# A change to a kernel

A Trainium2 kernel in raw Bass. Each change is traced through the code before it is run; then its result is given, and at the end why.

## The inputs

From the reference program:

~~~python
kernel_name = 'mk_cond_seq_d2_seqx_r4_d72e26'
~~~

The reference program's inputs, by name, type and shape:

~~~text
x: float32 [32, 256, 256]
cond_2048: float32 [32, 512]
mask_BxS_ff1: float32 [32, 256]
mask_BxS_ik0: int32 [32, 256]
L0_cond_norm_w: float32 [256]
L0_cond_norm_b: float32 [256]
L0_cond_q_w: float32 [256, 256]
L0_cond_q_b: float32 [256]
L0_cond_k_w: float32 [256, 256]
L0_cond_k_b: float32 [256]
L0_cond_v_w: float32 [256, 256]
L0_cond_v_b: float32 [256]
L0_cond_emb_w: float32 [512, 512]
L0_cond_emb_b: float32 [512]
L0_cond_sb_norm_w: float32 [256]
L0_cond_sb_norm_b: float32 [256]
L0_cond_out_w: float32 [256, 256]
L0_cond_out_b: float32 [256]
L1_cond_norm_scale: float32 [256]
L1_cond_norm_bias: float32 [256]
L1_cond_Wq: float32 [256, 256]
L1_cond_bq: float32 [256]
L1_cond_Wk: float32 [256, 256]
L1_cond_bk: float32 [256]
L1_cond_Wv: float32 [256, 256]
L1_cond_bv: float32 [256]
L1_cond_film_emb_W: float32 [512, 512]
L1_cond_film_emb_b: float32 [512]
L1_cond_film_norm_scale: float32 [256]
L1_cond_film_norm_bias: float32 [256]
L1_cond_film_out_W: float32 [256, 256]
L1_cond_film_out_b: float32 [256]
~~~

## The kernel

This version passes the check below. Parts that the changes do not touch are left out, as marked.

~~~python
from contextlib import ExitStack
import numpy as np
import concourse.bass as bass
from concourse import mybir
F32 = mybir.dt.float32
F32R = mybir.dt.float32r
I32 = mybir.dt.int32
ALU = mybir.AluOpType
ACT = mybir.ActivationFunctionType
AX = mybir.AxisListType
B = 32
T = 256
D = 256
H = 16
DH = 16
E = 512
EPS = 1e-5
NEG = -1.0e30
# ... lines 19 to 25 stand in the diff
EARLY = {(B + 1, 6): 0, (B + 2, 4): 1}
def ok(n):
    return 0 <= n < B
def landed(n, ring, copies=1):
    return 16 * copies * (n // ring + 1)
def stage(t, i, lag):
    s = 8 * t + i - lag
    return s // 8, s % 8
def kernel_body(nc, x, cond, mask_f, mask_i, weights, emb, cols, rows, ident_d, diag_d, fill, out):
    md = nc.dram_tensor("mask_parts", (B, 2, T), F32, kind="Internal").ap()
    nd = nc.dram_tensor("key_mask", (B, T), F32, kind="Internal").ap()
    yd = nc.dram_tensor("y_normed", (B, 128, 2, D), F32, kind="Internal").ap()
    with ExitStack() as ctx:
        def sb(name, shape, dt=F32, scope=ctx):
            return scope.enter_context(nc.sbuf_tensor("sb_" + name, shape, dt))
        def sem(name):
            return ctx.enter_context(nc.semaphore(name))
        psT = [ctx.enter_context(nc.psum_tensor(f"psT{i}", [128, 1024], F32)) for i in range(2)]
        psMM = ctx.enter_context(nc.psum_tensor("psM", [128, 1024], F32))
        psM = [psMM[:, 512 * i:512 * i + 512] for i in range(2)]
        psY = ctx.enter_context(nc.psum_tensor("psY", [128, 512], F32))
        psX = ctx.enter_context(nc.psum_tensor("psX", [128, 512], F32))
        Woh = [sb(f"Woh{l}", [128, 2, D]) for l in range(2)]
        Wol = [sb(f"Wol{l}", [128, 2, D]) for l in range(2)]
        W0h, W0l = sb("W0h", [128, 3, 2, D]), sb("W0l", [128, 3, 2, D])
        W1h, W1l = sb("W1h", [128, 3, 2, D]), sb("W1l", [128, 3, 2, D])
        with ExitStack() as first:
            heads_of = [[sb(f"{c}s{i}", [128, 8, T], scope=first) for c in "QK"] for i in range(RING)]
            Qs, Ks = ([pair[w] for pair in heads_of] for w in range(2))
        later = [sb(f"v{i}", [128, 2, T]) for i in range(8 * RING)]
        Vp = [sb(f"Vp{i}", [128, 2, H, 17]) for i in range(RING)]
        ident = sb("ident", [128, 128])
        xt = [sb(f"xt{i}", [128, 2, D]) for i in range(2)]
        xn = sb("xn", [128, 2, D])
        xT = sb("xT", [128, 2, T])
        xT2 = sb("xT2", [128, 2, T])
        qp = [sb(f"qp{i}", [128, 2, 2, T]) for i in range(2)]
        yT = [sb(f"yT{i}", [128, 4, T]) for i in range(2)]
# ... lines 64 to 74 left out
        mv = sb("mv", [128, 4, 2])
        ve = sb("ve", [128, 4])
        rs = sb("rs", [128, 4])
# ... lines 78 to 80 left out
        xT1 = [xT[:, :, :], xT2[:, :, :]]
# ... lines 82 to 96 left out
        xTl = [sb(f"xTl{i}", [128, 2, T]) for i in range(2)]
# ... lines 98 to 101 left out
        last = [sb(f"w{i}", [128, 2, T]) for i in range(8)]
        with ExitStack() as first:
# ... lines 104 to 106 left out
            cond_sb = sb("cond", [B, 2 * D], scope=first)
            tc = sb("tc", [128, 4, B], scope=first)
            fr, ones = (sb(n, [32, 2, T], scope=first) for n in ("fr", "ones"))
            sc = sb("sc", [128, 2, 2, B], scope=first)
            ev = sb("ev", [128, 2, 4, B], scope=first)
            mrow, mr2, mr3, keep = (sb(f"m{i}", [B, T], scope=first) for i in range(4))
            irow = sb("irow", [B, T], I32, scope=first)
            mp = sb("mp", [B, 2, T], scope=first)
        own = [sb(f"u{i}", [128, 2, T]) for i in range(13)]
        W = [[w[:, n, :, :] for n in range(3)] + [Wo[l][:, :, :]] for l, w in enumerate((W0, W1))]
        units = [u[:, :, :] for u in own + later + last]
        def unit():
            return units.pop(0)
        y0 = [unit() for _ in range(3)]
        xr = [unit() for _ in range(3)]
        xb = [unit() for _ in range(2)]
        ub, th = ([[unit() for _ in range(2)], None] for _ in range(2))
        hb = [[unit(), None], None]
        x1 = [unit() for _ in range(7)]
        hb[0][1] = unit()
        hh, hl = ([[unit() for _ in range(2)], None] for _ in range(2))
        kr = [unit() for _ in range(2)]
        km, ke, ken = (unit() for _ in range(3))
        tq, vk, kn, qe, yn = ([unit() for _ in range(2)] for _ in range(5))
        ub[1], th[1], hb[1], hh[1], hl[1] = ([unit() for _ in range(2)] for _ in range(5))
        ob = unit()
        R = [psT[0][:, 0:512], psT[0][:, 512:1024], psT[1][:, 0:512], psT[1][:, 512:1024],
             psM[0][:, :], psM[1][:, :], psY[:, :], psX[:, :]]
# ... lines 135 to 140 stand in the diff
        s_w0, s_w1 = sem("s_w0"), sem("s_w1")
        s_lw = [sem(f"s_lw{i}") for i in range(3)]
        s_qm, s_qf, s_hi, s_lo = (sem(f"s_{n}") for n in ("qm", "qf", "hi", "lo"))
        s_in = [[sem(f"s_{c}in{i}") for i in range(RING)] for c in "qk"]
        s_vm, s_v = sem("s_vm"), sem("s_v")
        s_sm, s_mx, s_cx, s_ct, s_cs = (sem(f"s_{n}") for n in ("sm", "mx", "cx", "ct", "cs"))
        s_cin = [sem(f"s_cin{i}") for i in range(2)]
        s_sT, s_ex, s_pv, s_ye, s_yt, s_yd, s_yr, s_y = (
            sem(f"s_{n}") for n in ("sT", "ex", "pv", "ye", "yt", "yd", "yr", "y"))
# ... lines 150 to 156 stand in the diff
        e_kr = [sem(f"e_kr{i}") for i in range(2)]
        e_out = sem("e_out")
        (e_f0, e_f1, e_o0, e_o1, e_tr, e_k, e_q, e_v, e_kt, e_qt, e_kv, e_y) = (
            sem(f"e_{n}") for n in ("f0", "f1", "o0", "o1", "tr", "k", "q", "v", "kt", "qt", "kv", "y"))
        (e_u0, e_u1, e_t0, e_t1, e_xn, e_xT, e_ke, e_kn, e_vk, e_qe, e_yn) = (
            sem(f"e_{n}") for n in ("u0", "u1", "t0", "t1", "xn", "xT", "ke", "kn", "vk", "qe", "yn"))
        (e_h0, e_h1, e_x1, e_st0, e_st1, e_xl, e_dq, e_mk, e_mq, e_bd, e_ken, e_yd, e_ob) = (
            sem(f"e_{n}") for n in ("h0", "h1", "x1", "st0", "st1", "xl", "dq", "mk", "mq", "bd", "ken", "yd",
                                    "ob"))
        e_xb, e_xo, e_rs0, e_rs1, e_qs = (sem(f"e_{n}") for n in ("xb", "xo", "rs0", "rs1", "qs"))
        e_hh0, e_hh1, e_hl0, e_hl1, e_kd, e_kb, s_wo = (
            sem(n) for n in ("e_hh0", "e_hh1", "e_hl0", "e_hl1", "e_kd", "e_kb", "s_wo"))
        e_hh, e_hl = (e_hh0, e_hh1), (e_hl0, e_hl1)
        e_f, e_u, e_t, e_h, e_o = (e_f0, e_f1), (e_u0, e_u1), (e_t0, e_t1), (e_h0, e_h1), (e_o0, e_o1)
        e_st, e_rs = (e_st0, e_st1), (e_rs0, e_rs1)
        block = ctx.enter_context(nc.Block())
        def freed(eng, t):
            if 1 <= t <= 4:
                eng.wait_ge(s_sT, 8 * (B - 4 + t))
            if t == 4:
                eng.wait_ge(s_pv, 4 * B)
        @block.sync
        def _(sp):
            def xload(n):
                sp.dma_start(xt[n % 2][:, :, :], x[n].rearrange("(k p) d -> p k d", p=128)).then_inc(s_x[n % 2], 16)
            def filled(i):
                for w, tile in enumerate((Qs[i], Ks[i])):
                    sp.dma_start(tile[3:128:4, :, :], ones[:, w:w + 1, :].to_broadcast([32, 8, T])).then_inc(p_fill, 16)
            xload(0)
            sp.dma_start(ident[:, :], ident_d).then_inc(s_ld[0], 16)
            sp.dma_start(mrow[:, :], mask_f).then_inc(s_ld[0], 16)
            sp.dma_start(irow[:, :], mask_i).then_inc(s_ld[0], 16)
            sp.dma_start(fr[:, :, :], fill).then_inc(s_ld[0], 16)
            sp.dma_start(col[:, :, :], cols).then_inc(s_ld[1], 16)
            for n in range(2):
                sp.dma_start(W0[:, n, :, :], weights[:, 0, n]).then_inc(s_lw[n], 16)
# ... lines 193 to 204 stand in the diff
            def others():
                sp.dma_start(W1[:, :, :, :], weights[:, 1, 0:3]).then_inc(s_ld[3], 16)
                sp.dma_start(diag[:, :], diag_d).then_inc(s_ld[3], 16)
                sp.dma_start(rb[:, 1:5, :], rows[1:5].rearrange("(a r) n -> a r n", a=1).to_broadcast([128, 4, D]))\
                    .then_inc(s_ld[3], 16)
                for l in range(2):
                    sp.dma_start(Wo[l][:, :, :], weights[:, l, 3]).then_inc(s_ld[3], 16)
                sp.wait_ge(p_mneg, 3)
                sp.dma_start(nd, mr3[:, :]).then_inc(s_md, 16)
            def parts(n, w):
                sp.wait_ge(s_lo, 2 * n + w + 1)
                if n >= RING:
                    sp.wait_ge(s_sT, 8 * (n - RING) + 8)
                dst, b = (Qs, Ks)[w][n % RING], s_in[w][n % RING]
                for r, part in enumerate(((0, 1, 0), (0, 0, 1))[w]):
                    sp.dma_start(dst[r:128:4, :, :], qp[w][:, part, :, :]).then_inc(b, 16)
                if w:
                    for o in range(2):
                        sp.dma_start(dst[64 * o + 7:64 * o + 64:32, :, :],
                                     md[n].rearrange("c (a t) -> c a t", a=1).to_broadcast([2, 8, T])).then_inc(b, 16)
                else:
                    sp.dma_start(dst[SHIFTS, :, :], zero[:, :]).then_inc(b, 16)
# ... lines 227 to 241 left out
            def second(t):
# ... lines 243 to 246 left out
                if ok(t - 1):
# ... lines 248 to 250 left out
                    sp.dma_start(kr[n % 2][:, 0, :], nd[n:n + 1, :].to_broadcast([128, T])).then_inc(e_kr[n % 2], 16)
# ... lines 252 to 255 left out
            for t in range(TURNS):
                if ok(t + 2):
                    sp.wait_ge(s_xn, t + 1)
# ... lines 259 to 261 left out
                if t < RING:
                    sp.wait_ge(p_fill, 32 * t + 32)
# ... lines 264 to 279 left out
                for i in range(8):
                    if (t, i) in EARLY:
                        second(EARLY[t, i])
            for t in range(len(EARLY), ROUNDS):
                second(t)
            sp.wait_ge(e_out, 16 * B)
        @block.gpsimd
        def _(g):
            g.memset(ph[:, :], -0.5).then_inc(p_pool, 1)
            g.wait_ge(p_pool, 1)
            g.memset(c64[:, :], 1.0 / 64).then_inc(p_pool, 1)
            g.memset(zero[:, :], 0.0).then_inc(p_pool, 1)
            def xnorm(n):
                g.wait_ge(s_st, 4 * n + 4)
                if n >= 1:
                    g.wait_ge(s_xn, n)
                k = slice(0, 2)
                g.tensor_scalar(ve[:, k], mv[:, k, 1], EPS, None, ALU.add).then_inc(s_rs, 1)
# ... lines 298 to 303 stand in the diff
                for k in range(2):
                    ins = g.tensor_scalar(xn[:, k, :], xt[n % 2][:, k, :], nm[:, k:k + 1], rs[:, k:k + 1],
                                          ALU.add, ALU.mult)
                ins.then_inc(s_xn, 1)
            def ynorm(n):
                g.wait_ge(s_yd, 8 * n + 8)
                if n >= 1:
                    g.wait_ge(s_y, n)
                k = slice(2, 4)
                g.tensor_scalar(ve[:, k], mv[:, k, 1], EPS, None, ALU.add).then_inc(s_yr, 1)
                g.wait_ge(s_yr, 3 * n + 1)
                g.tensor_tensor(rs[:, k], ve[:, k], ph[:, :], ALU.pow).then_inc(s_yr, 1)
                g.tensor_scalar(nm[:, k], mv[:, k, 0], -1.0, 0.0, ALU.mult, ALU.add).then_inc(s_yr, 1)
                g.wait_ge(s_yr, 3 * n + 3)
                if n >= 2:
                    g.wait_ge(s_yo[n % 2], landed(n - 2, 2))
                for k in range(2):
                    ins = g.tensor_scalar(Yn[n % 2][:, k, :], yr[:, k, :], nm[:, 2 + k:3 + k], rs[:, 2 + k:3 + k],
                                          ALU.add, ALU.mult)
                ins.then_inc(s_y, 1)
            def split(n, w):
                g.wait_ge(s_qf, 2 * n + w + 1)
                g.tensor_scalar(qp[w][:, 0, :, :].bitcast(F32R), qp[w][:, 1, :, :], 1.0, 0.0, ALU.mult, ALU.add)\
                    .then_inc(s_hi, 1)
                g.wait_ge(s_hi, 2 * n + w + 1)
                g.tensor_tensor(qp[w][:, 1, :, :].bitcast(F32R), qp[w][:, 1, :, :], qp[w][:, 0, :, :], ALU.subtract)\
                    .then_inc(s_lo, 1)
            def csplit(n):
# ... lines 332 to 336 left out
                g.tensor_scalar(hi.bitcast(F32R), c, 1.0, 0.0, ALU.mult, ALU.add).then_inc(s_cx, 1)
                g.wait_ge(s_cx, 2 * n + 1)
                g.tensor_tensor(lo.bitcast(F32R), c, hi, ALU.subtract).then_inc(s_cx, 1)
# ... lines 340 to 345 left out
            def xb_(n):
                if n == 0:
                    g.wait_ge(s_ld[3], 16 * LOADS[3])
# ... lines 349 to 352 left out
            def rs_(n, l, used):
# ... lines 354 to 357 left out
                g.tensor_scalar(ve[:, k], mv[:, k, 1], EPS, None, ALU.add).then_inc(e_rs[l], 1)
                g.wait_ge(e_rs[l], 4 * n + 1)
                g.tensor_tensor(rs[:, k], ve[:, k], ph[:, :], ALU.pow).then_inc(e_rs[l], 1)
                g.wait_ge(e_rs[l], 4 * n + 2)
                g.tensor_tensor(ve[:, k], mv[:, k, 0], rs[:, k], ALU.mult).then_inc(e_rs[l], 1)
                g.wait_ge(e_rs[l], 4 * n + 3)
                g.tensor_scalar(nm[:, k], ve[:, k], -1.0, None, ALU.mult).then_inc(e_rs[l], 1)
# ... lines 365 to 367 left out
            def kb_(n):
# ... lines 369 to 373 left out
                g.tensor_tensor(kb[:, 1, :], bq[:, 4:6], kb[:, 0, :], ALU.subtract).then_inc(e_kb, 1)
            def ken_(n):
# ... lines 376 to 378 left out
                for i in range(2):
                    ins = g.tensor_scalar(ken[:, i, :], ke[:, i, :], kd2[:, i:i + 1], 1.0, ALU.mult, ALU.mult)
                ins.then_inc(e_ken, 1)
            def hl_(n):
# ... lines 383 to 385 left out
                g.tensor_tensor(hl[1][n % 2].bitcast(F32R), hb[1][n % 2], hh[1][n % 2], ALU.subtract).then_inc(e_hl1, 1)
            def qs_(n):
                g.wait_ge(e_mq, n + 1)
                q4 = tq[n % 2].rearrange("p k (h d) -> p (k h) d", d=DH)
                g.tensor_tensor(q4, q4, qm[:, :].rearrange("p (h a) -> p h a", a=1).to_broadcast([128, 2 * H, DH]),
# ... lines 391 to 427 left out
        def _(a):
            a.wait_ge(s_ld[0], 16 * LOADS[0])
            a.activation(ones[:, :, :].bitcast(F32R), fr[:, :, :], ACT.Identity)
            a.wait_ge(p_pe, 1)
            for k, dst in enumerate((mT, kT)):
                ins = a.activation(dst[:, :, :], psX[:, 2 * B * k:2 * B * k + 2 * B].rearrange("p (k b) -> p k b", k=2),
                                   ACT.Identity)
            ins.then_inc(p_act, 1)
            a.wait_ge(p_act, 1)
            def exps(t, i):
                n, g = stage(t, i, LAG_S)
                if ok(n):
                    G = 8 * n + g
                    a.wait_ge(s_sT, G + 1)
                    if G >= 4:
                        a.wait_ge(s_pv, (G - 4) // 2 + 1)
                    a.activation(P[G % 4][:, :], psT[G % 2][:, :], ACT.Exp).then_inc(s_ex, 1)
            def xturned(n):
                a.wait_ge(s_xtr, n + 1)
                if n >= 1:
                    a.wait_ge(s_vm, n)
                a.activation(xT[:, :, :].bitcast(F32R), psX[:, :].rearrange("p (k t) -> p k t", k=2),
                             ACT.Identity).then_inc(s_xT, 1)
            def qk(n, w):
                a.wait_ge(s_qm, 2 * n + w + 1)
# ... lines 453 to 459 stand in the diff
                a.wait_ge(s_vm, n + 1)
                if n >= RING:
# ... lines 462 to 468 stand in the diff
                a.wait_ge(s_ct, n + 1)
                if n >= 1:
                    a.wait_ge(s_cin[(n - 1) % 2], landed(n - 1, 2))
                a.activation(ct[:, :].bitcast(F32R), psY[0:64, 0:128], ACT.Identity).then_inc(s_cs, 1)
            def yturn(n, gr):
                a.wait_ge(s_pv, 4 * n + gr + 1)
                if n >= 2:
                    a.wait_ge(s_yt, 2 * n - 2)
                a.activation(yT[n % 2][:, gr, :], psY[:, 0:T], ACT.Identity).then_inc(s_ye, 1)
            def u_(n, l, src):
                a.wait_ge(e_f[l], n + 1)
                if n == 0:
                    a.wait_ge(p_film, 22)
                if n >= 2:
                    a.wait_ge(e_h[l], n - 1)
                for d in range(2):
                    ins = a.activation(ub[l][n % 2][:, d, :], src[:, d, :], ACT.Identity,
                                       bias=FB[:, l, d, n:n + 1], scale=FA[:, l, d, n:n + 1])
# ... lines 487 to 492 left out
            def xn_(n):
# ... lines 494 to 496 left out
                else:
                    a.wait_ge(s_xtr, B)
                for i in range(2):
                    ins = a.activation(xn[:, i, :], x1[n % 7][:, i, :], ACT.Identity, bias=nm[:, i:i + 1],
                                       scale=rs[:, i:i + 1])
                ins.then_inc(e_xn, 1)
            def yn_(n):
# ... lines 504 to 506 left out
                for i in range(2):
                    ins = a.activation(yn[n % 2][:, i, :], yr[:, i, :], ACT.Identity, bias=nm[:, 2 + i:3 + i],
                                       scale=rs[:, 2 + i:3 + i])
                ins.then_inc(e_yn, 1)
            def xT_(n):
# ... lines 512 to 516 left out
                a.activation(xT1[n % 2].bitcast(F32R), r_tr, ACT.Identity).then_inc(e_xT, 1)
# ... lines 518 to 525 left out
            def vk_(n):
# ... lines 527 to 529 left out
                for i in range(2):
                    ins = a.activation(vk[n % 2][:, i, :], r_v[:, i, :], ACT.Identity, scale=kT[:, i, n:n + 1])
                ins.then_inc(e_vk, 1)
            def hh_(n, l):
# ... lines 534 to 536 left out
                a.activation(hh[l][n % 2].bitcast(F32R), hb[l][n % 2], ACT.Identity).then_inc(e_hh[l], 1)
# ... lines 538 to 542 left out
            def kn_(n):
# ... lines 544 to 546 left out
                a.activation(kn[n % 2], r_kt, ACT.Identity).then_inc(e_kn, 1)
# ... lines 548 to 563 left out
                if ok(t - 2):
                    vk_(t - 2)
                if ok(t - 1):
                    xn_(t - 1)
                if ok(t - 2):
                    ke_(t - 2)
                if ok(t - 1):
                    xT_(t - 1)
                if ok(t - 5):
                    hh_(t - 5, 1)
                if ok(t - 4):
                    u_(t - 4, 1, r_f1)
            def slot(t, i):
                if (t, i) in ((0, 2), (0, 4)):
                    a.wait_ge(p_pe, 1 + i // 2)
                    a.wait_ge(s_ld[1], 16 * LOADS[1])
                    for c in range(i - 2, i):
                        ins = a.activation(bq[:, c:c + 1], psM[i // 2 - 1][:, c % 2:c % 2 + 1], ACT.Identity,
# ... lines 582 to 603 stand in the diff
                    xturned(t)
                if i == 2 and ok(t - 4):
                    yturn(t - 4, 2)
                if i == 3 and ok(t):
                    qk(t, 0)
                if i == 4 and ok(t - 4):
                    yturn(t - 4, 3)
                if i == 5 and ok(t):
                    qk(t, 1)
                if i == 6 and ok(t - 3):
                    yturn(t - 3, 0)
                if i == 7 and ok(t - 2):
                    cturned(t - 2)
                if i == 7 and ok(t):
                    vmask(t)
                exps(t, i)
            for t in range(TURNS):
                for i in range(8):
# ... lines 622 to 627 left out
        def _(v):
            def stats(n, k):
                if k == 0:
                    v.wait_ge(s_x[n % 2], landed(n, 2))
                    if n >= 1:
                        v.wait_ge(s_xn, n)
                v.bn_stats(st[:, k, :], xt[n % 2][:, k, :]).then_inc(s_st, 1)
                v.wait_ge(s_st, 4 * n + 2 * k + 1)
                v.bn_aggr(mv[:, k, :], st[:, k, :]).then_inc(s_st, 1)
            stats(0, 0)
            stats(0, 1)
            v.wait_ge(s_ld[0], 16 * LOADS[0])
            v.tensor_scalar(mr3[:, :], irow[:, :], 1, None, ALU.is_equal).then_inc(p_mneg, 1)
            v.wait_ge(p_mneg, 1)
            v.tensor_scalar(keep[:, :], mr3[:, :], -1.0, 1.0, ALU.mult, ALU.add).then_inc(p_mneg, 1)
            v.wait_ge(p_mneg, 2)
            v.tensor_scalar(mr3[:, :], mr3[:, :], NEG, None, ALU.mult).then_inc(p_mneg, 1)
            v.tensor_scalar(mr2[:, :], mrow[:, :], -1.0, 1.0, ALU.mult, ALU.add).then_inc(p_ve, 1)
            v.wait_ge(p_ve, 1)
            v.tensor_scalar(mr2[:, :], mr2[:, :], -1000000.0, None, ALU.mult).then_inc(p_ve, 1)
# ... lines 648 to 650 left out
            v.tensor_tensor(mp[:, 1, :].bitcast(F32R), mr2[:, :], mp[:, 0, :], ALU.subtract).then_inc(p_ve, 1)
            def scaled(l, n, part):
                wh, wl, scaled_of = ((W0h, W0l, s_w0), (W1h, W1l, s_w1))[l]
                if part == 0:
                    for k in range(2):
                        ins = v.tensor_scalar(wh[:, n, k, :].bitcast(F32R), W[l][n][:, k, :], col[:, l, k:k + 1], None,
                                              ALU.mult)
                else:
                    v.wait_ge(scaled_of, 2 * n + 1)
                    for k in range(2):
                        ins = v.scalar_tensor_tensor(wl[:, n, k, :].bitcast(F32R), W[l][n][:, k, :], col[:, l, k:k + 1],
                                                     wh[:, n, k, :], ALU.mult, ALU.subtract)
# ... lines 663 to 667 left out
            def out_weight(l, part):
                if part == 0:
                    v.tensor_copy(Woh[l][:, :, :].bitcast(F32R), Wo[l][:, :, :]).then_inc(s_wo, 1)
                else:
                    v.wait_ge(s_wo, 2 * l + 1)
                    v.tensor_tensor(Wol[l][:, :, :].bitcast(F32R), Wo[l][:, :, :], Woh[l][:, :, :], ALU.subtract)\
                        .then_inc(s_wo, 1)
            v.wait_ge(s_ld[1], 16 * LOADS[1])
            first_weight(0)
            def film(step):
                if step == 0:
                    v.wait_ge(p_act, 6)
                    for l in range(2):
                        for d in range(2):
                            v.tensor_scalar(sc[:, l, d, :], ev[:, l, d, :], col[:, l, 8 + d:9 + d], 1.0, ALU.add,
                                            ALU.add).then_inc(p_film, 1)
                    v.wait_ge(p_film, 6)
                elif step < 3:
                    l = step - 1
                    for d in range(2):
                        v.tensor_scalar(FA[:, l, d, :], sc[:, l, d, :], col[:, l, 12 + d:13 + d], 0.5, ALU.mult,
                                        ALU.mult).then_inc(p_film, 1)
                        v.scalar_tensor_tensor(FB[:, l, d, :], sc[:, l, d, :], col[:, l, 14 + d:15 + d],
                                               ev[:, l, 2 + d, :], ALU.mult, ALU.add).then_inc(p_film, 1)
                else:
                    v.wait_ge(p_film, 14)
                    for l in range(2):
                        for d in range(2):
                            v.tensor_scalar(FB[:, l, d, :], FB[:, l, d, :], col[:, l, 10 + d:11 + d], 0.5, ALU.add,
                                            ALU.mult).then_inc(p_film, 1)
                    v.wait_ge(s_ld[3], 16 * LOADS[3])
                    for k in range(4):
                        v.tensor_copy(BD[:, k, 128:136], diag[:, 0:128].rearrange("p (h e) -> p h e", e=DH)[:, :, 0])\
# ... lines 701 to 707 left out
            def xlow(n):
# ... lines 709 to 711 left out
                v.tensor_tensor(xT2[:, :, :].bitcast(F32R), psX[:, :].rearrange("p (k t) -> p k t", k=2),
                                xT[:, :, :], ALU.subtract).then_inc(s_xl, 1)
            def divide(n, k):
# ... lines 715 to 720 left out
                v.tensor_tensor(yr[:, k, :].rearrange("p (h d) -> p h d", d=DH), ps[:, :, 0:16],
                                rd[:, :].rearrange("p (h a) -> p h a", a=1).to_broadcast([128, H, DH]),
                                ALU.mult).then_inc(s_yd, 1)
            def ystats(n, k):
# ... lines 725 to 727 left out
                v.bn_aggr(mv[:, 2 + k, :], st[:, 2 + k, :]).then_inc(s_yd, 1)
            def h_(n, l):
# ... lines 730 to 732 left out
                v.scalar_tensor_tensor(hb[l][n % 2], th[l][n % 2], 1.0, ub[l][n % 2], ALU.add, ALU.mult)\
# ... lines 734 to 740 left out
            def st0_(n):
# ... lines 742 to 746 left out
                for i in range(2):
                    v.wait_ge(e_st0, 4 * n + 1 + i)
                    v.bn_aggr(mv[:, i, :], st[:, i, :]).then_inc(e_st0, 1)
            def st1_(n):
# ... lines 751 to 755 left out
                for i in range(2):
                    v.wait_ge(e_st1, 4 * n + 1 + i)
                    v.bn_aggr(mv[:, 2 + i, :], st[:, 2 + i, :]).then_inc(e_st1, 1)
            def xl_(n):
# ... lines 760 to 764 left out
                v.tensor_tensor(xTl[n % 2][:, :, :].bitcast(F32R), r_tr, xT1[n % 2], ALU.subtract).then_inc(e_xl, 1)
# ... lines 766 to 779 left out
            def bd_(n):
# ... lines 781 to 783 left out
                for f in range(2):
                    ins = v.scalar_tensor_tensor(BD[:, 2 * (n % 2) + f, 0:128], r_kv[:, f, 0:128], bq[:, 6 + f:7 + f],
                                                 diag[:, :], ALU.add, ALU.mult)
                ins.then_inc(e_bd, 1)
            def yd_(n):
# ... lines 789 to 793 left out
                ps = psT[0][:, :].rearrange("p (c w) -> p c w", c=4)
                v.reciprocal(rd2[:, :, :], ps[:, :, 128:136]).then_inc(e_yd, 1)
                v.wait_ge(e_yd, 2 * n + 1)
                v.tensor_tensor(yr[:, :, :].rearrange("p i (f h e) -> p (i f) h e", f=2, e=DH),
                                ps[:, :, 0:128].rearrange("p c (h e) -> p c h e", e=DH),
                                rd2[:, :, :].rearrange("p c (h a) -> p c h a", a=1).to_broadcast([128, 4, 8, DH]),
                                ALU.mult).then_inc(e_yd, 1)
            def hl_(n):
# ... lines 802 to 804 left out
                v.tensor_tensor(hl[0][n % 2].bitcast(F32R), hb[0][n % 2], hh[0][n % 2], ALU.subtract).then_inc(e_hl0, 1)
# ... lines 806 to 816 left out
            def mq_(n):
# ... lines 818 to 820 left out
                v.tensor_reduce(qm[:, :], tq[n % 2].rearrange("p k (h d) -> p (k h) d", d=DH), AX.X, ALU.max,
                                negate=True).then_inc(e_mq, 1)
            def second(t):
# ... lines 824 to 829 left out
                if ok(t - 5):
                    h_(t - 5, 1)
                if ok(t):
                    h_(t, 0)
                if ok(t - 2):
                    dk_(t - 2)
                    dq_(t - 2)
                    mq_(t - 2)
                if ok(t - 3):
                    bd_(t - 3)
                if ok(t):
                    hl_(t)
                if ok(t - 2):
                    kd_(t - 2)
                if ok(t - 6):
                    ob_(t - 6)
                if ok(t - 1):
                    xl_(t - 1)
# ... lines 848 to 854 stand in the diff
                    v.tensor_copy(vbx[:, :].bitcast(F32R), rb[:, 0, :]).then_inc(p_vb, 1)
# ... lines 856 to 870 stand in the diff
                    film(i // 2)
                if t in (6, 7, 8) and i in (1, 5):
                    scaled(1, t - 6, i // 4)
                if t in (9, 10) and i in (1, 5):
                    out_weight(t - 9, i // 4)
                n, j = stage(t, i, LAG_M)
                if ok(n):
                    reduce(n, j)
                if i == 0 and ok(t - 5):
                    divide(t - 5, 1)
                if i == 1 and ok(t):
                    xlow(t)
                if (t, i) == (0, 1):
# ... lines 884 to 889 stand in the diff
                if i in (3, 5) and t >= 1 and ok(t + 1):
                    stats(t + 1, i // 2 - 1)
                if i == 4 and ok(t - 4):
                    divide(t - 4, 0)
                if i == 6 and ok(t - 4):
                    ystats(t - 4, 0)
            for t in range(TURNS):
                for i in range(8):
                    if (t, i) in EARLY:
                        second(EARLY[t, i])
                    slot(t, i)
            for t in range(len(EARLY), ROUNDS):
                second(t)
        @block.tensor
        def _(pe):
            def product(dst, lhs, rhs, o=None, r=None, last=True):
                def part(a, d, k):
                    return (a[:, d, :] if k is None else a[:, d, 128 * k:128 * k + 128]).bitcast(F32R)
                terms = [(a, b, d) for a, b in ((0, 1), (1, 0), (0, 0)) for d in range(2)]
                for m, (a, b, d) in enumerate(terms):
                    ins = pe.matmul(dst, part(lhs[a], d, o), part(rhs[b], d, r), start=(m == 0), stop=(last and m == 5))
                return ins
            def natural(dst, l, n):
                for i in range(2):
                    ins = product(dst[:, i, :], (hh[l][n % 2], hl[l][n % 2]), (Woh[l], Wol[l]), o=i)
                return ins
            def turned(dst, src):
                for a in range(2):
                    for b in range(2):
                        ins = pe.transpose(dst[:, a, 128 * b:128 * b + 128], src[b][:, 128 * a:128 * a + 128],
                                           ident[:, :])
                return ins
            def column(dst, l, w):
                for o in range(2):
                    for k in range(2):
                        ins = pe.matmul(dst[:, o:o + 1], W[l][w][:, k, 128 * o:128 * o + 128],
                                        col[:, l, 2 + k:3 + k], start=(k == 0), stop=(k == 1))
                return ins
            def row(dst, l, w):
                for k in range(2):
                    ins = pe.matmul(dst, col[:, l, 2 + k:3 + k].to_broadcast([128, 128]), W[l][w][:, k, :],
                                    start=(k == 0), stop=(k == 1))
                return ins
            def embed(c):
                for k in range(4):
                    ins = pe.matmul(psT[0][:, B * c:B * c + B], EW[:, c // 4, k, 128 * (c % 4):128 * (c % 4) + 128],
                                    cT[:, k, :], start=(k == 0), stop=(k == 3))
                return ins
            pe.wait_ge(s_ld[0], 16 * LOADS[0])
            pe.wait_ge(p_mneg, 2)
            for n, src in enumerate((mrow, keep)):
                for k in range(2):
                    c = 2 * B * n + B * k
                    ins = pe.transpose(psX[:, c:c + B], src[:, 128 * k:128 * k + 128], ident[0:B, 0:B])
            ins.then_inc(p_pe, 1)
            pe.wait_ge(p_act, 1)
            def scores(n, g):
# ... lines 947 to 951 left out
                for m in range(2):
                    for o in range(2):
                        p, c = 64 * o, 512 * o + 256 * m
                        ins = pe.matmul(psT[G % 2][:, c:c + 256],
# ... lines 956 to 971 left out
            def values(n, gr):
                pe.wait_ge(s_ex, 8 * n + 2 * gr + 2)
                if gr == 0:
                    pe.wait_ge(s_v, n + 1)
# ... lines 976 to 979 left out
                elif gr == 2 and n >= 1:
                    pe.wait_ge(s_yd, 8 * n - 2)
                elif gr >= 1:
                    pe.wait_ge(s_ye, 4 * n + gr)
                for m in range(2):
                    for j in range(4):
                        Pj = P[(8 * n + 2 * gr + j // 2) % 4]
                        c0 = 512 * (j % 2) + 256 * m
                        ins = pe.matmul(psY[32 * j:32 * j + 17, 0:T], Vp[n % RING][:, m, 4 * gr + j, :],
                                        Pj[:, c0:c0 + 256], start=(m == 0), stop=(m == 1))
                ins.then_inc(s_pv, 1)
            def cturn(n):
                pe.wait_ge(s_cx, 2 * n + 2)
                if n >= 1:
                    pe.wait_ge(s_ye, 4 * n - 3)
                pe.transpose(psY[0:64, 0:128], cx[:, :, :, :].rearrange("p o c k -> p (o c k)"), ident[:, :])\
                    .then_inc(s_ct, 1)
            def yturn(n, k):
                if k == 0:
                    pe.wait_ge(s_ye, 4 * n + 4)
                elif ok(n + 1):
                    pe.wait_ge(s_ye, 4 * n + 6)
                else:
                    pe.wait_ge(s_yd, 8 * n + 2)
                for q in range(4):
                    ins = pe.transpose(psY[:, 128 * q:128 * q + 128], yT[n % 2][:, q, 128 * k:128 * k + 128],
                                       ident[:, :])
# ... lines 1007 to 1013 stand in the diff
                        ins = pe.transpose(psX[:, 256 * d + 128 * k:256 * d + 128 * k + 128],
                                           xn[:, k, 128 * d:128 * d + 128], ident[:, :])
                ins.then_inc(s_xtr, 1)
# ... lines 1017 to 1032 stand in the diff
                if n == 0:
                    pe.wait_ge(s_mx, 8 * B)
                pe.wait_ge(e_y0[n % 3], landed(n, 3))
                if n >= 7:
                    pe.wait_ge(e_ob, n - 6)
                elif n >= 1:
                    pe.wait_ge(e_u0, n)
                turned(r_f0, [y0[n % 3][:, i, :] for i in range(2)]).then_inc(e_f0, 1)
            def o0_(n):
                if n == 0:
                    pe.wait_ge(s_wo, 4)
                pe.wait_ge(e_hl0, n + 1)
                if n >= 4:
                    pe.wait_ge(e_u1, n - 3)
                elif n >= 1:
                    pe.wait_ge(e_x1, n)
                natural(r_o0, 0, n).then_inc(e_o0, 1)
            def k_(n):
                if n == 0:
# ... lines 1052 to 1056 left out
                elif n >= 1:
                    pe.wait_ge(e_mk, n)
                for o in range(2):
                    ins = product(r_k[:, o, :], (W1h[:, 1, :, :], W1l[:, 1, :, :]), (xT1[n % 2], xTl[n % 2]), o=o)
                ins.then_inc(e_k, 1)
            def q_(n):
# ... lines 1063 to 1067 left out
                for i in range(2):
                    ins = product(r_q[:, i, :], (xT1[n % 2], xTl[n % 2]), (W1h[:, 0, :, :], W1l[:, 0, :, :]), o=i)
                ins.then_inc(e_q, 1)
            def v_(n):
# ... lines 1072 to 1074 left out
                elif n >= 1:
                    pe.wait_ge(e_vk, n)
                for i in range(2):
                    ins = product(r_v[:, i, :], (xT1[n % 2], xTl[n % 2]), (W1h[:, 2, :, :], W1l[:, 2, :, :]), o=i)
# ... lines 1079 to 1107 left out
            def y_(n):
# ... lines 1109 to 1114 left out
                for i in range(2):
                    for f in range(2):
                        ins = pe.matmul(R[i][:, 256 * f:256 * f + 136], qe[n % 2][:, f, 128 * i:128 * i + 128],
                                        BD[:, 2 * (n % 2) + f, :], start=True, stop=True)
                ins.then_inc(e_y, 1)
            def tr_(n):
                if n == 0:
                    pe.wait_ge(s_v, B)
# ... lines 1123 to 1125 left out
                turned(r_tr, [xn[:, i, :] for i in range(2)]).then_inc(e_tr, 1)
# ... lines 1127 to 1144 left out
                    k_(t - 2)
                    v_(t - 2)
                    q_(t - 2)
                if ok(t - 3):
                    kv_(t - 3)
                if ok(t - 6):
                    o1_(t - 6)
                if ok(t - 1):
                    tr_(t - 1)
                if ok(t - 3):
                    y_(t - 3)
                if ok(t - 4):
                    f1_(t - 4)
                if ok(t - 2):
                    qt_(t - 2)
            def slot(t, i):
                if (t, i) == (0, 1):
                    pe.wait_ge(s_ld[1], 16 * LOADS[1])
# ... lines 1163 to 1178 stand in the diff
                                           ident[0:B, 0:B])
                    ins.then_inc(p_pe, 1)
# ... lines 1181 to 1186 stand in the diff
                    pe.wait_ge(p_pool, 4)
                n, g = stage(t, i, LAG_S)
                if ok(n):
                    scores(n, g)
                n, j = stage(t, i, LAG_M)
                if ok(n):
                    rowmax(n, j)
                if 13 <= 8 * t + i < 21:
                    ins = embed(8 * t + i - 13)
                    if (t, i) == (2, 4):
# ... lines 1197 to 1205 stand in the diff
                if i == 0 and ok(t - 5):
                    yturn(t - 5, 1)
                if i == 1 and ok(t - 4):
                    values(t - 4, 2)
                if i == 2 and ok(t):
                    qk(t, 0)
                if i == 3 and ok(t - 4):
                    values(t - 4, 3)
                if i == 4 and ok(t - 4):
                    yturn(t - 4, 0)
                if i == 4 and ok(t):
                    qk(t, 1)
                if i == 5 and ok(t - 3):
                    values(t - 3, 0)
                if i == 6 and ok(t - 2):
                    cturn(t - 2)
                if i == 6 and ok(t):
                    vals(t)
# ... lines 1224 to 1234 left out
def by_d(arrays):
    return [np.moveaxis(np.asarray(a).reshape(*a.shape[:-1], 4, 2, 2, DH), (-3, -2, -1, -4), (-4, -3, -2, -1))
            .reshape(a.shape) for a in arrays]
def packed(inputs):
# ... lines 1239 to 1245 left out
    fill = np.zeros((2, 16, 2, T), np.float32)
    fill[:, 1::8, 0] = fill[:, 0::8, 1] = 1.0
    r = np.stack([np.asarray(a) for a in layer(inputs, 0, "v_b out_b") + layer(inputs, 1, "bq bv film_out_b")])
    return {
# ... lines 1250 to 1254 left out
        "diag": np.kron(np.eye(128 // DH, dtype=np.float32), np.ones((DH, DH), np.float32)),
        "fill": fill.reshape(32, 2, T),
    }
def kernel(**inputs):
# ... lines 1259 to 1261 left out
    given = {
        "x": inputs["x"], "cond": inputs["cond_2048"], "mask_f": inputs["mask_BxS_ff1"],
# ... lines 1264 to 1270 left out
    args.append(nc.dram_tensor("out_0", (B, T, D), F32, kind="ExternalOutput").ap())
# ... lines 1272 to 1274 left out
~~~

## The check

Each version is built for the chip and then run in the instruction-level simulator with its race detector on. The run must end, and the outputs must be finite and agree with the reference within bounds. A version can fail by a data race, a semaphore race, a deadlock, NaN or inf, wrong values, a read of memory that it has not written, or a refusal by the build. The simulator fills memory that was never written with NaN and refuses most reads of bytes that still belong to an earlier tile.

## Change 1, to the kernel above

~~~diff
--- before.py
+++ after.py
@@ -19,7 +19,7 @@
 RING = 4
 LAG_M = 13
 LAG_S = 26
-LOADS = (4, 2, 2, 5)
+LOADS = (4, 2, 1, 5)
 SHIFTS, MASKS = slice(3, 128, 32), slice(7, 128, 32)
 TURNS = B + 5
 ROUNDS = B + 6
@@ -135,6 +135,9 @@
         r_v, r_q, r_kt, r_f0, r_f1, r_k, r_tr = (
             R[b].rearrange("p (k t) -> p k t", k=2) for b in (0, 2, 3, 4, 5, 6, 7))
         r_qt, r_o0, r_kv, r_o1 = r_q, r_f1, r_k, r_f0
+        apart = {("q", 0): R[0], ("k", 0): R[1], ("v", 0): R[2], ("q", 1): R[3], ("v", 1): R[1]}
+        def home(what, n):
+            return apart.get((what, n), psX[:, :])
         s_ld = [sem(f"s_ld{i}") for i in range(4)]
         s_x = [sem(f"s_x{i}") for i in range(2)]
         s_st, s_rs, s_xn, s_xtr, s_xT, s_xl = (sem(f"s_{n}") for n in ("st", "rs", "xn", "xtr", "xT", "xl"))
@@ -150,7 +153,7 @@
         s_yo = [sem(f"s_yo{i}") for i in range(2)]
         p_ve, p_pe, p_act, p_pool, p_mneg, p_film = (
             sem(f"p_{n}") for n in ("ve", "pe", "act", "pool", "mneg", "film"))
-        p_fill, p_vb = sem("p_fill"), sem("p_vb")
+        p_fill, p_vb, s_cond = sem("p_fill"), sem("p_vb"), sem("s_cond")
         s_md = sem("s_md")
         e_y0 = [sem(f"e_y0{i}") for i in range(3)]
         e_xr = [sem(f"e_xr{i}") for i in range(3)]
@@ -193,12 +196,12 @@
             xload(1)
             sp.dma_start(W0[:, 2, :, :], weights[:, 0, 2]).then_inc(s_lw[2], 16)
             sp.dma_start(rb[:, 0, :], rows[0:1, :].to_broadcast([128, D])).then_inc(s_ld[1], 16)
+            sp.dma_start(cond_sb[:, :], cond).then_inc(s_cond, 16)
             sp.wait_ge(p_ve, 4)
             sp.dma_start(md.rearrange("b c t -> b (c t)"), mp[:, :, :]).then_inc(s_md, 16)
             sp.wait_ge(p_act, 1)
             filled(0)
             sp.wait_ge(s_lw[2], 16)
-            sp.dma_start(cond_sb[:, :], cond).then_inc(s_ld[2], 16)
             sp.dma_start(EW[:, :, :, :], emb).then_inc(s_ld[2], 16)
             sp.wait_ge(s_md, 16)
             sp.wait_ge(p_pool, 3)
@@ -298,6 +301,8 @@
                 g.wait_ge(s_rs, 3 * n + 1)
                 g.tensor_tensor(rs[:, k], ve[:, k], ph[:, :], ALU.pow).then_inc(s_rs, 1)
                 g.tensor_scalar(nm[:, k], mv[:, k, 0], -1.0, 0.0, ALU.mult, ALU.add).then_inc(s_rs, 1)
+                if n == 1:
+                    return
                 g.wait_ge(s_rs, 3 * n + 3)
                 if n >= 1:
                     g.wait_ge(s_xtr, n)
@@ -453,7 +458,7 @@
                 if n >= 1:
                     a.wait_ge(s_in[w][(n - 1) % RING], landed(n - 1, RING, (4, 5)[w]))
                 for o in range(2):
-                    ins = a.activation(qp[w][:, 1, o, :], psX[:, T * o:T * o + T], ACT.Identity,
+                    ins = a.activation(qp[w][:, 1, o, :], home("qk"[w], n)[:, T * o:T * o + T], ACT.Identity,
                                        bias=bq[:, 2 * w + o:2 * w + o + 1])
                 ins.then_inc(s_qf, 1)
             def vmask(n):
@@ -462,7 +467,7 @@
                     a.wait_ge(s_pv, 4 * (n - RING) + 4)
                 for k in range(2):
                     ins = a.activation(Vp[n % RING][:, k, :, 0:16],
-                                       psX[:, 256 * k:256 * k + 256].rearrange("p (h d) -> p h d", d=DH),
+                                       home("v", n)[:, 256 * k:256 * k + 256].rearrange("p (h d) -> p h d", d=DH),
                                        ACT.Identity, scale=mT[:, k, n:n + 1])
                 ins.then_inc(s_v, 1)
             def cturned(n):
@@ -582,22 +587,22 @@
                                            bias=col[:, 0, 4 + c:5 + c])
                     ins.then_inc(p_act, 1)
                     a.wait_ge(p_act, 1 + i // 2)
-                if (t, i) == (1, 2):
+                if (t, i) == (1, 4):
                     a.wait_ge(p_pe, 5)
                     a.activation(tc[:, :, :], psM[1][:, 0:4 * B].rearrange("p (k b) -> p k b", k=4), ACT.Tanh,
                                  scale=0.5).then_inc(p_act, 1)
-                if (t, i) == (2, 2):
+                if (t, i) == (2, 5):
                     a.wait_ge(p_pe, 6)
+                    a.activation(ev[:, :, :, :], psT[0][:, 0:8 * B].rearrange("p (l o b) -> p l o b", l=2, o=4),
+                                 ACT.Identity).then_inc(p_act, 1)
+                if (t, i) == (2, 7):
+                    a.wait_ge(p_pe, 7)
                     for o in range(2):
                         a.activation(bq[:, 4 + o:5 + o], psT[0][:, 512 + o:513 + o], ACT.Identity,
                                      bias=col[:, 1, 6 + o:7 + o])
                         ins = a.activation(bq[:, 6 + o:7 + o], psT[0][:, 514 + o:515 + o], ACT.Identity,
                                            bias=col[:, 1, 16 + o:17 + o])
                     ins.then_inc(p_act, 1)
-                if (t, i) == (2, 6):
-                    a.wait_ge(p_pe, 7)
-                    a.activation(ev[:, :, :, :], psT[0][:, 0:8 * B].rearrange("p (l o b) -> p l o b", l=2, o=4),
-                                 ACT.Identity).then_inc(p_act, 1)
                 if i == 0 and ok(t - 4):
                     yturn(t - 4, 1)
                 if i == 1 and ok(t):
@@ -848,7 +853,7 @@
                 if ok(t - 3):
                     yd_(t - 3)
             def slot(t, i):
-                if (t, i) == (0, 6):
+                if (t, i) == (0, 2):
                     v.wait_ge(p_pe, 4)
                     v.tensor_tensor(rb[:, 0, :], rb[:, 0, :], psY[:, 0:256], ALU.add).then_inc(p_vb, 1)
                     v.wait_ge(p_vb, 1)
@@ -856,15 +861,15 @@
                     v.wait_ge(p_vb, 2)
                     v.tensor_tensor(vbx[64:128, :].bitcast(F32R), rb[64:128, 0, :], vbx[64:128, :], ALU.subtract)\
                         .then_inc(p_vb, 1)
-                if (t, i) == (1, 2):
+                if (t, i) == (1, 4):
                     v.wait_ge(p_act, 4)
                     v.scalar_tensor_tensor(cT[:, :, :], tc[:, :, :], 1.0,
                                            psM[1][:, 0:4 * B].rearrange("p (k b) -> p k b", k=4),
                                            ALU.add, ALU.mult).then_inc(p_film, 1)
                     v.wait_ge(p_film, 1)
                     v.tensor_scalar(cT[:, :, :], cT[:, :, :], 0.5, None, ALU.mult).then_inc(p_film, 1)
-                if (t, i) == (2, 2):
-                    v.wait_ge(p_pe, 6)
+                if (t, i) == (2, 7):
+                    v.wait_ge(p_pe, 7)
                     v.tensor_tensor(rb[:, 2, :], rb[:, 2, :], psT[1][:, 0:256], ALU.add)
                     v.tensor_tensor(rb[:, 3, :], rb[:, 3, :], psT[1][:, 512:768], ALU.add).then_inc(p_ve, 1)
                 if t == 5 and i % 2 == 1:
@@ -884,6 +889,12 @@
                     stats(1, 0)
                     stats(1, 1)
                     first_weight(1)
+                    v.wait_ge(s_rs, 5)
+                    v.wait_ge(s_xtr, 1)
+                    for k in range(2):
+                        ins = v.tensor_scalar(xn[:, k, :], xt[1][:, k, :], mv[:, k, 0:1], rs[:, k:k + 1],
+                                              ALU.subtract, ALU.mult)
+                    ins.then_inc(s_xn, 1)
                     first_weight(2)
                 if i == 2 and ok(t - 5):
                     ystats(t - 5, 1)
@@ -1007,7 +1018,9 @@
                 ins.then_inc(s_yt, 1)
             def xturn(n):
                 pe.wait_ge(s_xn, n + 1)
-                if n >= 1:
+                if n == 2:
+                    pe.wait_ge(s_qf, 4)
+                elif n >= 3:
                     pe.wait_ge(s_v, n)
                 for d in range(2):
                     for k in range(2):
@@ -1017,16 +1030,19 @@
             def qk(n, w):
                 if w == 0:
                     pe.wait_ge(s_xl, n + 1)
-                else:
+                elif n >= 2:
                     pe.wait_ge(s_qf, 2 * n + 1)
                 for o in range(2):
-                    ins = product(psX[:, 256 * o:256 * o + 256], (W0h[:, w, :, :], W0l[:, w, :, :]), (xT, xT2), o=o)
+                    ins = product(home("qk"[w], n)[:, 256 * o:256 * o + 256], (W0h[:, w, :, :], W0l[:, w, :, :]), (xT, xT2), o=o)
                 ins.then_inc(s_qm, 1)
             def vals(n):
-                pe.wait_ge(s_qf, 2 * n + 2)
+                if n >= 1:
+                    pe.wait_ge(s_qf, 2 * n + 2)
                 for k in range(2):
-                    dst = psX[:, 256 * k:256 * k + 256]
+                    dst = home("v", n)[:, 256 * k:256 * k + 256]
                     product(dst, (xT, xT2), (W0h[:, 2, :, :], W0l[:, 2, :, :]), o=k, last=False)
+                    if n == 0 and k == 0:
+                        pe.wait_ge(p_vb, 3)
                     ins = pe.matmul(dst, c64[:, :].bitcast(F32R), vbx[:, :].bitcast(F32R), start=False, stop=True)
                 ins.then_inc(s_vm, 1)
             def f0_(n):
@@ -1163,16 +1179,15 @@
                 if t == 0 and i in (1, 3):
                     pe.wait_ge(s_lw[i // 2], 16)
                     column(psM[i // 2][:, 0:2], 0, i // 2).then_inc(p_pe, 1)
-                if (t, i) == (0, 5):
+                if (t, i) == (0, 3):
                     pe.wait_ge(s_lw[2], 16)
                     row(psY[:, 0:256], 0, 2).then_inc(p_pe, 1)
                 if t == 0 and i in (2, 4, 6):
                     pe.wait_ge(s_w0, i)
                 if (t, i) == (0, 6):
-                    pe.wait_ge(p_vb, 3)
                     pe.wait_ge(p_pool, 2)
-                if (t, i) == (1, 1):
-                    pe.wait_ge(s_ld[2], 16 * LOADS[2])
+                if (t, i) == (1, 3):
+                    pe.wait_ge(s_cond, 16)
                     pe.wait_ge(p_act, 3)
                     for k in range(4):
                         ins = pe.transpose(psM[1][:, B * k:B * k + B], cond_sb[:, 128 * k:128 * k + 128],
@@ -1181,6 +1196,7 @@
                 if (t, i) == (1, 5):
                     pe.wait_ge(p_act, 4)
                     pe.wait_ge(p_film, 2)
+                    pe.wait_ge(s_ld[2], 16 * LOADS[2])
                 if (t, i) == (3, 2):
                     pe.wait_ge(p_act, 6)
                     pe.wait_ge(p_ve, 5)
@@ -1197,9 +1213,13 @@
                         ins.then_inc(p_pe, 1)
                 if (t, i) == (2, 1):
                     pe.wait_ge(s_ld[3], 16 * LOADS[3])
+                    pe.wait_ge(s_v, 2)
                     column(psT[0][:, 512:514], 1, 1)
+                if (t, i) == (2, 3):
                     column(psT[0][:, 514:516], 1, 2)
+                if (t, i) == (2, 5):
                     row(psT[1][:, 0:256], 1, 0)
+                if (t, i) == (2, 6):
                     row(psT[1][:, 512:768], 1, 2).then_inc(p_pe, 1)
                 if i == 0 and ok(t):
                     xturn(t)
~~~

### Trace

1. Hunks in order.
 - `LOADS[2]` goes from 2 to 1. `apart`/`home` place q0, k0, v0, q1, v1 in R[0], R[1], R[2], R[3], R[1]; everything else stays in psX.
 - `s_cond` is new; the `cond_sb` load moves earlier and counts on it.
 - Pool `xnorm(1)` returns after ve, rs, nm.
 - ACT `qk` and `vmask` read `home`. ACT tc moves to (1,4), ev to (2,5), bq 4..7 to (2,7), with ev now before bq.
 - Vector: vbx work moves to (0,2), cT to (1,4), the rb adds to (2,7) on `p_pe` 7. At (0,1) Vector writes xn for n=1.
 - PE: `xturn`, `qk`, `vals` waits change; the `p_vb` wait moves into `vals(0)`; row psY moves to (0,3), the cond transposes to (1,3), the EW wait to (1,5); the column/row products spread over (2,1), (2,3), (2,5), (2,6).

2. Loads. `s_cond` has one increment of 16 and PE waits for 16 at (1,3). `s_ld[2]` now has only EW, 16 = 16*LOADS[2], waited at (1,5) before embed 0 (8+5-13 = 0). Both close.

3. `p_pe` order: setup 1, column (0,1) 2, column (0,3) 3, row psY (0,3) 4, cond transposes (1,3) 5, last embed (2,4) 6, row at (2,6) 7. ACT waits 5, 6, 7 for tc, ev, bq, and Vector waits 4 and 7. `p_act`: 1, 2, 3, tc 4, ev 5, bq 6. Film still waits 6 and PE at (3,2) waits 6. The counts match their producers.

4. Can the early slots deadlock? Vector at (0,2) waits `p_pe` 4, which needs PE (0,3). PE before that needs `s_w0` 2, from first_weight(0), and `s_xl` 1, from `xlow(0)`, which Vector issues at (0,1) just above. Vector's new `s_rs` 5 needs Pool after `s_st` 8, from `stats(1, ...)` issued just before; `s_xtr` 1 comes from PE (0,0). At (1,4), Vector waits ACT tc, ACT waits PE (1,3), and PE there waits `s_cond` and `p_act` 3. PE (2,1) waits `s_v` 2, from ACT (1,7). ACT `qk(1,0)` needs sync DMAs of `parts(0,0)`, whose waits do not include any of these later slots in the printed lines. No cycle appears.

5. PSUM banks. q0, k0, v0 use fresh banks R[0], R[1], R[2], so `qk(0,1)` and `vals(0)` need no wait for a reader. `xturn(1)` overwrites psX holding xT source 0: PE `qk(0,0)` has already waited `s_xl` 1, which follows ACT's copy and Vector's subtraction. q1 takes R[3]. k1 takes psX after `s_xl` 2 in `qk(1,0)`. `vals(1)` reuses R[1] after `s_qf` 4, past ACT's reading of k0. `xturn(2)` waits `s_qf` 4, so k1 has been read. n=2 and later return to psX: k2 waits `s_qf` 5, v2 waits `s_qf` 6, `xturn(3)` waits `s_v` 3. These close.

6. Boot users of psT. Embed at (1,5) writes R[0]; `p_act` 4 comes after ACT's `qk(0,0)`. Column at (2,1) writes R[1]; `pe.wait_ge(s_v, 2)` covers ACT's reading of v1. Rows at (2,5), (2,6) write R[2], R[3], both read before `s_v` 2. ACT ev reads R[0] after the last embed while PE writes R[1] to R[3], separate banks. ACT bq reads R[1] after `p_pe` 7 while Vector reads R[2], R[3]. Scores wait `p_act` 6 and `p_ve` 5 at (3,2). By the Trainium skill's PSUM page a collision needs the same bank and quadrant; none is left here. In psM[1], `rowmax` from (1,5) follows `p_film` 2, past tc and cT.

7. vbx: `vals(0)` waits `p_vb` 3 after its first product and before the first matmul that reads vbx; k=1 and later n follow in PE order. `c64` is covered by `p_pool` 2 at (0,6). Closed.

8. New xn for n=1. Operands: `xt[1]`, SBUF scalars `mv[:, k, 0:1]` and `rs[:, k:k+1]`, both fp32, legal. The value (x - mean) * rstd equals (x + nm) * rs. rs is written by Pool's pow, the fifth `s_rs` increment (3 from n=0, then ve 4, pow 5, nm 6). mv was completed before `s_st` 8, on which Pool waited. `s_xtr` 1 frees xn. Pool `xnorm(2)` waits `s_xn` 2, then `s_rs` 7, so ve and rs are not rewritten early. `s_xn` increments stay ordered: Pool 1, then Vector 2 after `s_xtr` 1, then Pool 3 after a wait on 2.

9. Who still uses what after `s_rs` 5? The sixth instruction, `g.tensor_scalar(nm[:, k], mv[:, k, 0], -1.0, ...)`, is kept for n=1: the `return` stands after it. It reads mv[:, 0:2, 0] on Pool. The next writer of those bytes is Vector's `stats(2, 0)` at (1,3), `v.bn_aggr(mv[:, k, :], ...)`, guarded by `v.wait_ge(s_xn, n)` with n=2. Formerly the second `s_xn` increment came from Pool after `s_rs` 6, so it covered the nm read. Now it comes from Vector after `s_rs` 5 only. Does 5 cover nm? No: nm is the increment to 6.

10. Is there another path from Pool's nm(1) to Vector before (1,3)? `s_x[0]` at 32 comes from `xload(2)`, gated in print by `s_xn` 1. `xlow(1)` at (1,1) hangs on ACT's `xturned(1)`, which waits `s_xtr` 2 and `s_vm` 1. PE's `xturn(1)` waits `s_xn` 2 (Vector's), and `vals(0)` waits `p_vb` (Vector's) and `p_pool` 2 (early memsets). ACT before (1,1) runs `qk(0, ...)` and `vmask(0)`, with no Pool wait for n=0. Pool's `split(0, w)` reaches ACT by sync and `s_in` only in `qk(1, w)`, at (1,3) for w=0 and at (1,5) for w=1, and that result does not return to Vector before its `stats(2, 0)`. `reduce` starts at stage 13, that is (1,5). Lines 259-261, 663-667 and 709-711 are left out and could hold a wait; no printed line gives one.

11. In time nm(1) would normally end long before, but the engines are independent and only semaphores order them, as the Trainium skill's architecture page states. The read on Pool and the write on Vector are therefore unordered in the printed code, whatever the simulated timing.

12. Forecast: the bank moves and counts hold, and no deadlock shows. The one opening is Pool's leftover nm read of mv for n=1 against Vector's `bn_aggr` for n=2, because `v.wait_ge(s_rs, 5)` stops one increment short and the Pool-side `s_xn` that covered it is gone. A race detector that follows semaphores should report a data race; the doubt is a wait in an unprinted line.

Verdict before the run: it fails with a data race (chance of passing: 36 in 100).

### Result

The version failed with a data race.

~~~text
RaceCondition: Single-core race (core 0)
WRITE(sb_mv) without proper synchronization with prior op READ(sb_mv) which is Pool instruction #20, but this WRITE is only synchronized with Pool instructions through #19.
Prior Instruction I-998 :  PL TensorScalarPtr out=[dt.float32@sb_nm_set:[[4, 128], [1, 2]]] in=[dt.float32@sb_mv_set:[[8, 128], [2, 2]], -1, 0] op0=AluOpType.mult reverse0=False op1=AluOpType.add reverse1=False apply_transpose=False is_tensor_scalar_addr=False is_scalar_tensor_tensor=False is_tensor_tensor_scan=False negate_second_output=False  update:S[s_rs]++1
Current Instruction I-6500 : DVE BNStatsAggregate wait:S[s_st]>=9 out=[dt.float32@sb_mv_set:[[8, 128], [1, 2]]] in=[dt.float32@sb_st_set:[[24, 128], [1, 6]]]  update:S[s_st]++1
~~~

## Trying a fix

Step 9 found this fault. Pool instruction #20 is its nm read of `mv`, the sixth `s_rs` increment; `v.wait_ge(s_rs, 5)` orders Vector's `bn_aggr`, at `s_st` >= 9, through #19 only. Vector must wait for 6 before it gives `s_xn` 2.

~~~diff
--- before.py
+++ after.py
@@ -890,5 +890,5 @@
                     stats(1, 1)
                     first_weight(1)
-                    v.wait_ge(s_rs, 5)
+                    v.wait_ge(s_rs, 6)
                     v.wait_ge(s_xtr, 1)
                     for k in range(2):
~~~

Six is the full `s_rs` count after n=1, so Vector's later `bn_aggr` follows the nm read, and Pool's next rewrite of `nm`, behind `s_xn` 2, follows the old write. Pool reaches the sixth increment with no wait after pow, so no deadlock comes in. No buffer or count is added. The remaining risk is a second fault that this race hid, in the moved banks or in a left-out wait. Chance of passing: 87 in 100.

The patched version passed the check.

The run passed, so the wait for six `s_rs` increments cures the race, and no second fault showed behind it; the patched version was not run on a chip. It keeps the Vector write of xn for n=1 and every bank move. Given up is only the overlap of that write with Pool's nm for n=1, which Vector does not read. The "must" above the diff is too strict: a wait for `s_rs` 6 on Vector anywhere between `stats(1, 1)` and the `bn_aggr` of `stats(2, 0)` would also order that write after the nm read; that version was not run.

## Why change 1 failed

Engines are ordered only through semaphores, as the Trainium skill's architecture page states, so a wait here orders Pool's instructions through the one whose increment it counts and not a later one, as the message shows. Before the change Pool itself gave the second `s_xn` increment, after `g.wait_ge(s_rs, 3 * n + 3)`, and `v.wait_ge(s_xn, n)` in `stats(2, 0)` therefore covered the nm read.

On a chip the missing order is real. Harm would need nm to lag until Vector reaches `stats(2, 0)` at slot (1,3), and would then put a wrong mean in nm. For n=1 no printed line uses nm after the `return`, so whether a chip would show it is unclear; not run.

The trace in hindsight. The forecast was right, and for the right cause; step 9 decided it.

Step 10 rested on left-out lines that could have held a wait; the result settles that none orders Pool's nm before the write. The other closings, on banks, loads and deadlock, are consistent with the patched version, which passed and differs by one count. One detail of step 6 is loose: the two columns in R[1] are issued at (2,1) and (2,3), before the last embed at (2,4), so while ACT's ev reads R[0], PE's boot rows go only to R[2] and R[3]; its conclusion of separate banks stands.

To carry over. When work moves from one engine to another and the original engine keeps some instructions, list every buffer those leftovers still read or write and check that each later conflicting access on another engine is ordered after the leftover, by the new semaphore count or by another wait. A count that covers only the instruction whose result is needed does not order the ones after it.
